# A change to a kernel

A Trainium2 kernel in raw Bass. Each change is traced through the code before it is run; then its result is given, and at the end why.

## The inputs

From the reference program:

~~~python
kernel_name = 'mk_xattn_seq_d1_seqx_r4_8824ba'
_drawn_inputs = setup_inputs
def setup_inputs(seed: int=0):
    np.random.seed(seed)
    _w = jnp.asarray
    def _rec_inputs():
        import jax
        import jax.numpy as jnp
        _rk = jax.random.key(seed)
        x = -0.000719 + 1.001 * jax.random.normal(jax.random.fold_in(_rk, 1), (8, 512, 320), jnp.float32)
        _lenS = 512 - jax.random.randint(jax.random.fold_in(_rk, 7), (8,), 0, max(1, 512 // 4) + 1, jnp.int32)
        _lenS2 = 64 - jax.random.randint(jax.random.fold_in(_rk, 8), (8,), 0, max(1, 64 // 4) + 1, jnp.int32)
        _ctx_2048P = jax.random.normal(jax.random.fold_in(_rk, 11), (8, 16, 512), jnp.float32)
        _ctx_2048c = jax.random.dirichlet(jax.random.fold_in(_rk, 511), 0.3 * jnp.ones((16,), jnp.float32), (8, 64))
        _ctx_2048t = jnp.einsum('bsk,bkd->bsd', _ctx_2048c, _ctx_2048P)
        _ctx_2048t = _ctx_2048t * jax.lax.rsqrt(jnp.mean(jnp.square(_ctx_2048t)) + 1e-12) * 0.953939
        ctx_2048 = 0.00257118 + 0.99863 * (_ctx_2048t + 0.3 * jax.random.normal(jax.random.fold_in(_rk, 611), (8, 64, 512), jnp.float32))
        fside_S_0 = jax.random.uniform(jax.random.fold_in(_rk, 12), (512,), jnp.float32, 0.0, 0.999706)
        return (x, ctx_2048, fside_S_0)
    x, ctx_2048, fside_S_0 = _rec_inputs()
    def _L0_xattn_setup():
        import jax, jax.numpy as jnp
        import numpy as np
        HEADS = 20
        NUM_TOKENS = 4
        IP_SCALE = 1.0
        SEM_SCALE = 0.5
        RESCALE = 1.0
        EPS = 1e-12
        def _l2norm(x, axis=-1):
            n = jnp.sqrt(jnp.sum(x * x, axis=axis, keepdims=True))
            return x / jnp.maximum(n, EPS)
        key = jax.random.key(seed)
        ks = jax.random.split(key, 10)
        B, S, C = (2, 256, 320)
        T, E = (81, 512)
        inp = {'hidden_states': jax.random.normal(ks[0], (B, S, C), jnp.float32), 'encoder_hidden_states': jax.random.normal(ks[1], (B, T, E), jnp.float32), 'spatial_mask': jax.random.uniform(ks[2], (S,), jnp.float32), 'W_q': jax.random.normal(ks[3], (C, C), jnp.float32) * C ** (-0.5), 'W_k': jax.random.normal(ks[4], (E, C), jnp.float32) * E ** (-0.5), 'W_v': jax.random.normal(ks[5], (E, C), jnp.float32) * E ** (-0.5), 'W_k_ip': jax.random.normal(ks[6], (E, C), jnp.float32) * E ** (-0.5), 'W_v_ip': jax.random.normal(ks[7], (E, C), jnp.float32) * E ** (-0.5), 'W_out': jax.random.normal(ks[8], (C, C), jnp.float32) * C ** (-0.5), 'b_out': jnp.zeros((C,), jnp.float32)}
        return inp
    _L0_xattn_all = _L0_xattn_setup()
    _L0_xattn_in = {k: v for k, v in _L0_xattn_all.items() if k in ('W_q', 'W_k', 'W_v', 'W_k_ip', 'W_v_ip', 'W_out', 'b_out')}
    del _L0_xattn_all
    return {'x': x, 'ctx_2048': ctx_2048, 'fside_S_0': fside_S_0, 'L0_xattn_W_q': _L0_xattn_in['W_q'], 'L0_xattn_W_k': _L0_xattn_in['W_k'], 'L0_xattn_W_v': _L0_xattn_in['W_v'], 'L0_xattn_W_k_ip': _L0_xattn_in['W_k_ip'], 'L0_xattn_W_v_ip': _L0_xattn_in['W_v_ip'], 'L0_xattn_W_out': _L0_xattn_in['W_out'], 'L0_xattn_b_out': _L0_xattn_in['b_out']}
def setup_inputs(seed=0):
    import zlib
    import numpy as np
    out = dict(_drawn_inputs(seed))
    spreads = {'L0_xattn_b_out': (0.0, 0.1)}
    factors = {}
    for name, (base, spread) in spreads.items():
        noise = np.random.default_rng([zlib.crc32(name.encode()), seed]).standard_normal(out[name].shape)
        drawn = base * np.exp(spread * noise) if base else spread * noise
        out[name] = jnp.asarray(drawn.astype(out[name].dtype))
    for name, factor in factors.items():
        out[name] = (out[name] * factor).astype(out[name].dtype)
    return out
~~~

## The kernel

This version passes the check below. Parts that the changes do not touch are left out, as marked.

~~~python
import math
from contextlib import ExitStack
import concourse.bass as bass
from concourse import mybir
F32 = mybir.dt.float32
F32R = mybir.dt.float32r
ALU = mybir.AluOpType
ACT = mybir.ActivationFunctionType
AX_X = mybir.AxisListType.X
P = 128
HEADS = 20
NIP = 4
SEM_SCALE = 0.5
EPS = 1e-12
GROUP = 4
DMA = 16
def xattn_kernel(nc, x, ctx_tokens, ip_mask, w_q, w_k, w_v, w_k_ip, w_v_ip, w_out, b_out, out):
    B, S, C = x.shape
    _, TOK, E = ctx_tokens.shape
    T = TOK - NIP
    D = C // HEADS
    SCALE = D ** -0.5
    TILES = S // P
    HALVES = TILES // 2
    HALF = 2 * P
    GROUPS = HEADS // GROUP
    UNITS = TILES * GROUPS
    GROWS = GROUP * D
    EC = E // P
    QC = -(-C // P)
    QROWS = [min(P, C - P * m) for m in range(QC)]
    PAIRS = B // 2
    NDIF = NIP - 1
    TABW = T + NDIF + D + 1
    FINW = NDIF + D + 1
    ALL_UNITS, ALL_TILES, ALL_HALVES = B * UNITS, B * TILES, B * HALVES
    XRING, YRING, SRING, ARING = 5, TILES, TILES, TILES
    ERING, TRING = 5, 4
    SLEAD, LEAD, TLEAD = 4, 3, 2
    HPC = P // D
    IPCOLS = HEADS * NDIF
    MASK_COL, ONE_COL = C + IPCOLS, C + IPCOLS + QC
    OUT_ROWS = ONE_COL + 1 - 2 * P
    KM_STEPS, GV_STEPS = GROUPS, 6
    SINGLE = ALL_TILES - TILES
    POST = [(t, 2) for t in range(0, SINGLE, 2)] + [(t, 1) for t in range(SINGLE, ALL_TILES)]
    assert TOK * 2 == P and C == 2 * P + 64 and GROWS * 2 == P and B == 8 and TILES == 4
    assert ONE_COL + 1 == QC * P
    es = ExitStack()
    with es:
        def sb(name, shape, dt=F32):
            return es.enter_context(nc.sbuf_tensor(name, shape, dt))
        def pb(name, shape):
            return es.enter_context(nc.psum_tensor(name, shape, F32))
        def sem(name):
            return es.enter_context(nc.semaphore(name))
        place_ctx = sb("place_ctx", [P, PAIRS * E])
        place_w = sb("place_w", [P, 4 * EC * C])
        place_ctxT = sb("place_ctxT", [P, 2 * EC * B * TOK])
        place_wq = sb("place_wq", [P, QC * C])
        place_used = {}
        def again(place, *shape):
            start = place_used.get(place.name, 0)
            place_used[place.name] = start + math.prod(shape)
            names = "abc"[:len(shape)]
            return place[:, start:start + math.prod(shape)].rearrange(
                f"p ({' '.join(names)}) -> p {' '.join(names)}", **dict(zip(names, shape)))
# ... lines 68 to 77 left out
        mask_sb = sb("mask_sb", [P, TILES])
# ... lines 79 to 96 left out
        u_nat = again(place_ctxT, B, C)
# ... lines 98 to 114 left out
        quad = sb("quad", [P, TILES, HEADS])
        sip = sb("sip", [P, SRING, HEADS, NDIF])
        fin = sb("fin", [P, TILES, HEADS, FINW])
        guard = again(place_ctxT, TILES, HEADS)
        quadc = again(place_ctxT, TILES, HEADS)
        rsum = again(place_ctxT, TILES, HEADS)
        lnq = again(place_ctxT, TILES, HEADS)
        rnorm = again(place_ctxT, TILES, HEADS)
        semn = again(place_wq, TILES, HEADS, NDIF)
        fused = again(place_wq, TILES, HEADS, NIP)
        ipmax = again(place_ctxT, TILES, HEADS)
        ipd = again(place_wq, TILES, HEADS, NIP)
        ipe = again(place_ctxT, TILES, HEADS, NIP)
        ipsum = again(place_ctxT, TILES, HEADS)
        iprec = again(place_ctxT, TILES, HEADS)
        ipw = sb("ipw", [P, TILES, HEADS])
        mixed = sb("mixed", [P, ARING, QC * P])
        attnT = sb("attnT", [P, QC * P], F32R)
        attnT_low = sb("attnT_low", [P, QC * P], F32R)
        y_sb = again(place_w, YRING, C)
        sc_ps = pb("sc_ps", [P, 2, 512])
        et_ps = pb("et_ps", [P, 2, 512])
        gv_ps = pb("gv_ps", [P, 2, 512])
        mi_ps = pb("mi_ps", [P, 2, 512])
        BANKS = [sc_ps[:, 0, :], sc_ps[:, 1, :], et_ps[:, 0, :], et_ps[:, 1, :], gv_ps[:, 0, :], gv_ps[:, 1, :]]
        in_ctx, in_wk, in_wq, in_wv = [sem(f"in_ctx{q}") for q in range(PAIRS)], sem("in_wk"), sem("in_wq"), sem("in_wv")
        in_wkip, in_wvip, in_wo, in_ip = sem("in_wkip"), sem("in_wvip"), sem("in_wo"), sem("in_ip")
        in_mask = sem("in_mask")
        in_x = [sem(f"in_x{n}") for n in range(XRING)]
        y_stored = [sem(f"y_stored{n}") for n in range(YRING)]
        consts_step, ident_made, consts_made, zeros_made = (
            sem("consts_step"), sem("ident_made"), sem("consts_made"), sem("zeros_made"))
        pre_ctxT, pre_k, pre_v, pre_ipn, pre_g, pre_vip, pre_u = (
# ... lines 148 to 166 left out
        scores_done, max_done, exp_done = sem("scores_done"), sem("max_done"), sem("exp_done")
        eT_done, eT_copied = sem("eT_done"), sem("eT_copied")
        gv_done, quad_done, fin_copied = sem("gv_done"), sem("quad_done"), sem("fin_copied")
        guard_made, quadc_made, rsum_made = sem("guard_made"), sem("quadc_made"), sem("rsum_made")
        lnq_made = sem("lnq_made")
        rnorm_made, semn_made, fused_made = sem("rnorm_made"), sem("semn_made"), sem("fused_made")
        attn_made, ipmax_made, ipd_made, ipe_made = (
            sem("attn_made"), sem("ipmax_made"), sem("ipd_made"), sem("ipe_made"))
        ipsum_made, iprec_made, ipw_made, pip_made = (
            sem("ipsum_made"), sem("iprec_made"), sem("ipw_made"), sem("pip_made"))
        attnT_done, attnT_hi, attnT_lo, out_done, y_made = (
            sem("attnT_done"), sem("attnT_hi"), sem("attnT_lo"), sem("out_done"), sem("y_made"))
        last_done, last_hi, last_lo = sem("last_done"), sem("last_hi"), sem("last_lo")
        LAST_ATTN, LAST_IP, LAST_OUT = BANKS[0], BANKS[1][:, 0:P], BANKS[2][:, 0:C]
        last_attnT, last_attnT_low = xh[:].rearrange("p c t -> p (c t)"), xl[:].rearrange("p c t -> p (c t)")
        out_t = out.rearrange("b (t p) c -> (b t) p c", p=P)
        def x_half(half):
            return x.rearrange("b (h t p) c -> (b h) p t c", p=P, t=2)[half]
        def q_lo_at(m, half):
            return q_lo, m + 1 if half == 0 else QC + half
        def q_copied_at(m, half):
            return q_copied, (QC - 1) * (half - 1) + m + 1
        def q_split_at(m, half):
            return q_split, (QC - 1) * (half - 1) + m + 1
        def post_at(u, after):
            for g, (t, n) in enumerate(POST):
                if GROUPS * (t + n) + after == u:
                    return g
            return None
        def ring(g):
            t, n = POST[g]
            return slice(t % TILES, t % TILES + n)
        def post_of(t):
            return t // 2 if t < SINGLE else SINGLE // 2 + t - SINGLE
        HALF_UNITS = UNITS // HALVES
        MISC = {}
        for h in range(ALL_HALVES):
            if h + 1 < ALL_HALVES:
                for n, hu in enumerate((0, 3, 5)):
                    MISC[HALF_UNITS * h + hu] = ("q", n, h + 1)
            if h + 2 < ALL_HALVES:
                for n, hu in enumerate((7, 8)):
                    MISC[HALF_UNITS * h + hu] = ("x", n, h + 2)
        for t in range(0, SINGLE, 2):
            at = HALF_UNITS * (t // 2 + 1) + 9
            MISC[at], MISC[at + 2] = ("at", 0, t), ("o", 0, t)
            at += 5 if t + 2 < SINGLE else 3
            MISC[at], MISC[at + 2] = ("at", 0, t + 1), ("o", 0, t + 1)
        for t, at in zip(range(SINGLE, ALL_TILES - 1), (5, 9, 14)):
            MISC[ALL_UNITS - HALF_UNITS + at], MISC[ALL_UNITS - HALF_UNITS + at + 2] = ("at", 0, t), ("o", 0, t)
        def misc_task(u):
            return MISC.get(u, ("", 0, 0))
        MISC_ORDER = [("x", 0, 0), ("x", 1, 0), ("q", 0, 0), ("q", 1, 0), ("q", 2, 0), ("v", 0, 0), ("x", 0, 1), ("x", 1, 1)]
        MISC_ORDER += [misc_task(u) for u in range(ALL_UNITS + UNITS) if misc_task(u)[0]]
        def misc_bank(task):
            return MISC_ORDER.index(task) % 2
        def bank_released(task):
            at = MISC_ORDER.index(task) - 2
            if at < 0:
                return None
            kind, n, index = MISC_ORDER[at]
            by_pool = kind == "q" and index > 0 and n < QC - 1
            return {"x": (xT_lo, 2 * index + n + 1), "q": q_copied_at(n, index) if by_pool else q_lo_at(n, index), "v": (v_copied, PAIRS),
                    "at": (attnT_lo, index + 1), "o": (y_made, index + 1)}[kind]
        K_BANKS, U_BANKS = (5, 4, 3), (3, 4, 5, 3, 4)
        def u_batch(u):
            b, s = divmod(u, UNITS)
            return b if s == 12 and b < B else None
        block = es.enter_context(nc.Block())
        @block.sync
        def _(sp):
            for q in range(PAIRS):
                sp.dma_start(ctx_nat[:, q, :], ctx_tokens.rearrange("(q b) t e -> q (b t) e", b=2)[q]).then_inc(in_ctx[q], DMA)
                if q == 0:
                    sp.dma_start(ip_nat[:], ctx_tokens[:, T:TOK, :]).then_inc(in_ip, DMA)
            sp.dma_start(x_nat[:, 0], x_half(0)).then_inc(in_x[0], DMA)
            sp.dma_start(wv, w_v.rearrange("(c p) n -> p c n", p=P)).then_inc(in_wv, DMA)
            sp.dma_start(wk, w_k.rearrange("(c p) n -> p c n", p=P)).then_inc(in_wk, DMA)
            sp.dma_start(wkip, w_k_ip.rearrange("(c p) n -> p c n", p=P)).then_inc(in_wkip, DMA)
            def load_square(nat, w, loaded, copies):
                sp.dma_start(nat[:, 0:QC - 1], w[0:2 * P, :].rearrange("(c p) n -> p c n", p=P)).then_inc(loaded, DMA)
                for row in copies:
                    sp.dma_start(nat[row:row + 64, QC - 1], w[2 * P:C, :]).then_inc(loaded, DMA)
            load_square(wq_nat, w_q, in_wq, (0, 64))
            sp.dma_start(wvip, w_v_ip.rearrange("(c p) n -> p c n", p=P)).then_inc(in_wvip, DMA)
            load_square(wo, w_out, in_wo, (0,))
            sp.dma_start(mask_sb[:], ip_mask.rearrange("(t p) -> p t", p=P)).then_inc(in_mask, DMA)
            for half in range(1, XRING):
                sp.dma_start(x_nat[:, half], x_half(half)).then_inc(in_x[half], DMA)
            def place_u(b):
                for m in range(2):
                    r, blk = 24 * (b % 4) + (B if b < 4 else 0), 2 * m + b // 4
                    sp.dma_start(u_nat[64 + 24 * m:88 + 24 * m, b], u_sb[r:r + 24, blk]).then_inc(u_placed[b], DMA)
                sp.dma_start(u_nat[112:124, b], u_sb[B + 12 * b:B + 12 * b + 12, 4]).then_inc(u_placed[b], DMA)
                for m in range(QC):
                    sp.dma_start(u_nat[124 + m:125 + m, b], u_sb[b:b + 1, 2 * m]).then_inc(u_placed[b], DMA)
            sp.wait_ge(u_copied, 5)
            place_u(0)
            sp.dma_start(u_nat[0:64], w_out[2 * P:C, :].unsqueeze(1).to_broadcast([64, B, C])).then_inc(u_shared, DMA)
            sp.dma_start(u_nat[127:128], b_out.rearrange("(a b c) -> a b c", a=1, b=1).to_broadcast([1, B, C])).then_inc(u_shared, DMA)
            for t in range(ALL_TILES):
                sp.wait_ge(y_made, t + 1)
                sp.dma_start(out_t[t], y_sb[:, t % YRING]).then_inc(y_stored[t % YRING], DMA)
                half = t // 2 + XRING
                if t % 2 == 1 and half < ALL_HALVES:
                    sp.dma_start(x_nat[:, half % XRING], x_half(half)).then_inc(in_x[half % XRING], DMA)
                if t % TILES == 0 and t // TILES + 1 < B:
                    place_u(t // TILES + 1)
            for s in range(YRING):
                sp.wait_ge(y_stored[s], DMA * B)
        @block.gpsimd
        def _(pool):
# ... lines 279 to 306 left out
            def km_step(b, c):
                g.tensor_tensor(
                    km[:, b % 2, c].rearrange("p s (j t) -> p s j t", t=TOK),
                    ktok[:, :, c, TOK * b:TOK * b + TOK].unsqueeze(2).to_broadcast([P, 2, GROUP, TOK]),
                    group_mask[:].unsqueeze(1).unsqueeze(3).to_broadcast([P, 2, GROUP, TOK]),
                    ALU.mult).then_inc(km_made, 1)
# ... lines 313 to 343 left out
            def builds(t, part):
                b, s = divmod(t, TILES)
                if b + 1 >= B:
                    return
                k = 2 * s + part
                if k == 0 and b == 0:
                    pool.wait_ge(v_copied, PAIRS)
                if k == 0 and b > 0:
                    pool.wait_ge(scores_done, UNITS * b)
                    pool.wait_ge(gv_done, UNITS * b)
                for c in ((0,), (1,), (2,), (3,), (4,), (), (), ())[k]:
                    km_step(b + 1, c)
                if k == 5:
                    pool.wait_ge(fused_made, t // 2)
                    pool.sem_inc(pool_turn, 1)
                if k == 6:
                    pool.wait_ge(ipd_made, t // 2)
                    pool.sem_inc(pool_turn, 1)
                if k == 7:
                    pool.wait_ge(pip_made, t // 2)
                    pool.sem_inc(pool_turn, 1)
                for n in ((), (), (), (), (), (0, 1), (2, 3), (4, 5))[k]:
                    tab_step(b + 1, n)
            def split_q(half, m):
# ... lines 368 to 377 left out
                pool.sem_inc(q_split, 1)
            def normalize(g):
                n, tiles = POST[g][1], ring(g)
                pool.wait_ge(rsum_made, g + 1)
                nc.gpsimd.tensor_tensor(
                    mixed[:, tiles, 0:C].rearrange("p t (h d) -> p t h d", d=D), fin[:, tiles, :, NDIF:NDIF + D],
                    rsum[:, tiles].unsqueeze(3).to_broadcast([P, n, HEADS, D]), ALU.mult).then_inc(attn_made, 1)
            def fuse(g):
                n, tiles = POST[g][1], ring(g)
                pool.wait_ge(rnorm_made, g + 1)
                nc.gpsimd.tensor_tensor(semn[:, tiles], fin[:, tiles, :, 0:NDIF],
                                        rnorm[:, tiles].unsqueeze(3).to_broadcast([P, n, HEADS, NDIF]), ALU.mult).then_inc(semn_made, 1)
                pool.wait_ge(semn_made, g + 1)
                nc.gpsimd.tensor_tensor(fused[:, tiles, :, 0:NDIF], semn[:, tiles], sip[:, tiles], ALU.add).then_inc(fused_made, 1)
            def centre(g):
                n, tiles = POST[g][1], ring(g)
                pool.wait_ge(ipmax_made, g + 1)
                nc.gpsimd.tensor_tensor(ipd[:, tiles], fused[:, tiles], ipmax[:, tiles].unsqueeze(3).to_broadcast([P, n, HEADS, NIP]),
                                        ALU.subtract).then_inc(ipd_made, 1)
            def weigh(g):
                (t, n), tiles = POST[g], ring(g)
                pool.wait_ge(iprec_made, g + 1)
                pool.sem_inc(pool_turn, 1)
                nc.gpsimd.tensor_tensor(ipw[:, tiles], iprec[:, tiles],
                                        mask_sb[:, t % TILES:t % TILES + n].unsqueeze(2).to_broadcast([P, n, HEADS]),
                                        ALU.mult).then_inc(ipw_made, 1)
                pool.wait_ge(ipw_made, g + 1)
                nc.gpsimd.tensor_tensor(
                    mixed[:, tiles, C:C + IPCOLS].rearrange("p t (h n) -> p t h n", n=NDIF), ipe[:, tiles, :, 0:NDIF],
                    ipw[:, tiles].unsqueeze(3).to_broadcast([P, n, HEADS, NDIF]), ALU.mult).then_inc(pip_made, 1)
            def half(h):
                before = h > 0
                builds(2 * h, 0)
                split_q(h + 1, 0)
                if before:
                    normalize(h - 1)
                    fuse(h - 1)
                builds(2 * h, 1)
                if before:
                    centre(h - 1)
                split_q(h + 1, 1)
                builds(2 * h + 1, 0)
                if before:
                    weigh(h - 1)
                builds(2 * h + 1, 1)
            for h in range(SINGLE // 2 + 1):
                half(h)
            for g in range(SINGLE // 2, len(POST)):
                normalize(g)
                if g > SINGLE // 2:
                    weigh(g - 1)
                fuse(g)
                centre(g)
            weigh(len(POST) - 1)
        @block.scalar
        def _(act):
            nc.scalar.preload_act_table_set("natural_log_exp_and_others")
            def x_hi(half, n):
                act.wait_ge(xT_done, 2 * half + n + 1)
                ps = mi_ps[:, misc_bank(("x", n, half)), :]
                if n == 0:
                    nc.scalar.copy(xh[:, 0:2, :], ps.rearrange("p (c t) -> p c t", c=2)).then_inc(xT_hi, 1)
                else:
                    nc.scalar.copy(xh[0:64, 2, :], ps[64:P, 0:HALF]).then_inc(xT_hi, 1)
            def copy_q(half, m):
                act.wait_ge(q_done, QC * half + m + 1)
                if half > 1:
                    act.wait_ge(*q_split_at(m, half - 1))
                nc.scalar.copy(q_full[:, m, :], mi_ps[:, misc_bank(("q", m, half)), 0:HALF]).then_inc(q_copied, 1)
            def q_high(half, m):
                act.wait_ge(q_done, QC * half + m + 1)
                ps = mi_ps[:, misc_bank(("q", m, half)), :]
                for a in range(QROWS[m] // 64):
                    last = nc.scalar.copy(qs[0:64, half % 2, 2 * m + a, :], ps[64 * a:64 * a + 64, 0:HALF])
                last.then_inc(q_hi, 1)
            def exps(u):
                slot, bank = u % ERING, u % 2
                act.wait_ge(max_done, u + 1)
                for j in range(GROUP):
                    last = nc.scalar.activation(e_sb[:, slot, TOK * j:TOK * j + T], sc_ps[:, bank, TOK * j:TOK * j + T],
                                                ACT.Exp, bias=negmax[:, slot, j:j + 1])
                last.then_inc(exp_done, 1)
            def copy_fin(u):
                t, c = divmod(u, GROUPS)
                act.wait_ge(quad_done, u + 1)
                ps = gv_ps[:, u % 2, 0:GROUP * TABW].rearrange("p (h w) -> p h w", w=TABW)
                nc.scalar.copy(fin[:, t % TILES, GROUP * c:GROUP * c + GROUP, :], ps[:, :, T:TABW]).then_inc(fin_copied, 1)
            def copy_eT(u):
                act.wait_ge(eT_done, u + 1)
                nc.scalar.copy(eT[:, u % TRING, :], et_ps[:, u % 2, 0:2 * P]).then_inc(eT_copied, 1)
            for q in range(PAIRS):
                if q % 2 == 0:
                    act.wait_ge(pre_ctxT, q + 1)
                    nc.scalar.copy(ctxT[:, :, P * q:P * q + P],
                                   BANKS[q].rearrange("p (c t) -> p c t", c=EC)).then_inc(ctxT_act, 1)
                else:
                    act.wait_ge(ctxT_dve, q // 2 + 1)
                nc.scalar.copy(ctxM[:, :, P * q:P * q + P].rearrange("p c (b t) -> p c b t", t=TOK)[:, :, :, 0:T],
                               BANKS[q].rearrange("p (c b t) -> p c b t", b=2, t=TOK)[:, :, :, 0:T]).then_inc(ctxM_text, 1)
# ... lines 477 to 502 left out
            exps(1)
            act.wait_ge(pre_v, PAIRS)
            nc.scalar.copy(v_sb[:, PAIRS - 1, :], mi_ps[:, 1, 0:C]).then_inc(v_copied, 1)
            x_hi(1, 0)
            x_hi(1, 1)
            copy_eT(0)
            for n in range(5):
                rows = 96 + B * (n % 2 == 0)
                act.wait_ge(pre_u, n + 1)
                nc.scalar.copy(u_sb[0:rows, n], BANKS[U_BANKS[n]][0:rows, 0:C]).then_inc(u_copied, 1)
            exps(2)
            copy_eT(1)
            def slot(u):
                norm, ip = post_at(u, 3), post_at(u, 5)
                if 0 <= u - 2 < ALL_UNITS:
                    copy_fin(u - 2)
                kind, m, index = misc_task(u - 1)
                if kind == "x":
                    x_hi(index, m)
                if kind == "q" and m < QC - 1:
                    copy_q(index, m)
                if kind == "q" and m == QC - 1:
                    q_high(index, m)
                if kind == "at":
                    act.wait_ge(attnT_done, index + 1)
                    nc.scalar.copy(attnT[:], mi_ps[:, misc_bank(("at", 0, index)), 0:QC * P]).then_inc(attnT_hi, 1)
                if norm is not None:
                    act.wait_ge(quadc_made, norm + 1)
                    nc.scalar.activation(lnq[:, ring(norm)], quadc[:, ring(norm)], ACT.Ln).then_inc(lnq_made, 1)
                if u + LEAD < ALL_UNITS:
                    exps(u + LEAD)
                if norm is not None:
                    act.wait_ge(lnq_made, norm + 1)
                    nc.scalar.activation(rnorm[:, ring(norm)], lnq[:, ring(norm)], ACT.Exp, scale=-0.5).then_inc(rnorm_made, 1)
                if u + TLEAD < ALL_UNITS:
                    copy_eT(u + TLEAD)
                if ip is not None:
                    act.wait_ge(ipd_made, ip + 1)
                    nc.scalar.activation(ipe[:, ring(ip)], ipd[:, ring(ip)], ACT.Exp).then_inc(ipe_made, 1)
                b = u_batch(u)
                if b is not None:
                    act.wait_ge(u_shared, 2 * DMA)
                    act.wait_ge(u_placed[b], 6 * DMA)
                    nc.scalar.copy(u_all[0:OUT_ROWS, b, 0], u_nat[0:OUT_ROWS, b]).then_inc(u_hi_made, 1)
            for u in range(ALL_UNITS + GROUPS + 1):
                slot(u)
            act.wait_ge(last_done, 1)
            nc.scalar.copy(last_attnT[:, 0:2 * P], LAST_ATTN[:, 0:2 * P]).then_inc(last_hi, 1)
            act.wait_ge(last_done, 2)
            nc.scalar.copy(last_attnT[:, 2 * P:3 * P], LAST_IP).then_inc(last_hi, 1)
        @block.vector
        def _(dve):
            v = nc.vector
            v.memset(tab[:], 0.0).then_inc(zeros_made, 1)
            def x_low(half, n):
                dve.wait_ge(xT_hi, 2 * half + n + 1)
                ps = mi_ps[:, misc_bank(("x", n, half)), :]
                if n == 0:
                    v.tensor_tensor(xl[:], ps.rearrange("p (c t) -> p c t", c=2), xh[:, 0:2, :].bitcast(F32),
                                    ALU.subtract).then_inc(xT_lo, 1)
                else:
                    v.tensor_tensor(xh[64:P, 2, :], ps[64:P, 0:HALF], xh[0:64, 2, :].bitcast(F32),
                                    ALU.subtract).then_inc(xT_lo, 1)
            def q_low(half, m):
                dve.wait_ge(q_hi, q_lo_at(m, half)[1])
# ... lines 568 to 573 left out
                else:
                    c = GROUPS - 1
                    v.tensor_tensor(q_rest[64:P], ps[0:64, 0:HALF], qs[0:64, half % 2, c, :].bitcast(F32),
                                    ALU.subtract).then_inc(q_rested, 1)
                    dve.wait_ge(q_rested, half + 1)
                    last = v.tensor_tensor(qs[64:P, half % 2, c, :], ps[64:P, 0:HALF], q_rest[64:P], ALU.add)
                last.then_inc(q_lo, 1)
            def maxima(u):
                t, c = divmod(u, GROUPS)
                dve.wait_ge(scores_done, u + 1)
                ps = sc_ps[:, u % 2, 0:GROUP * TOK].rearrange("p (h t) -> p h t", t=TOK)
                v.tensor_copy(sip[:, t % SRING, GROUP * c:GROUP * c + GROUP, :], ps[:, :, T:T + NDIF])
                v.tensor_reduce(negmax[:, u % ERING, :], ps[:, :, 0:T], AX_X, ALU.max, negate=True).then_inc(max_done, 1)
            def quadratic(u):
                t, c = divmod(u, GROUPS)
                dve.wait_ge(gv_done, u + 1)
                for j in range(GROUP):
                    h = GROUP * c + j
                    last = v.tensor_tensor_reduce(
                        out=junk[:, u % 2, j, 0:T], in0=gv_ps[:, u % 2, TABW * j:TABW * j + T],
                        in1=e_sb[:, u % ERING, TOK * j:TOK * j + T], scale=1.0, scalar=0.0,
                        op0=ALU.mult, op1=ALU.add, accum_out=quad[:, t % TILES, h:h + 1])
                last.then_inc(quad_done, 1)
            dve.wait_ge(in_ip, DMA)
            v.tensor_tensor_reduce(out=ip_sq[:], in0=ip_nat[:], in1=ip_nat[:], scale=1.0, scalar=0.0,
                                   op0=ALU.mult, op1=ALU.add, accum_out=ip_ss[:]).then_inc(ip_step, 1)
            dve.wait_ge(ip_step, 1)
            v.tensor_scalar(ip_ssc[:], ip_ss[:], EPS * EPS, None, ALU.max).then_inc(ip_step, 1)
# ... lines 602 to 630 left out
            v.tensor_tensor(ip_dif[:, :, :, 0:NDIF], by_batch[:, :, :, T:T + NDIF],
                            by_batch[:, :, :, TOK - 1:TOK].to_broadcast([P, EC, B, NDIF]), ALU.subtract)
            v.tensor_copy(ip_dif[:, :, :, NDIF:NIP], by_batch[:, :, :, TOK - 1:TOK]).then_inc(ip_dif_made, 1)
            dve.wait_ge(wo_hi_made, 1)
            v.tensor_tensor(wo_parts[:, 1], wo[:, 0:2], wo_parts[:, 0].bitcast(F32), ALU.subtract).then_inc(wo_lo_made, 1)
            for m in range(QC):
                for a in range(QROWS[m] // 64):
                    for half in range(2):
                        c = 2 * m + a
                        dve.wait_ge(k_hi, 2 * c + 2)
                        v.scalar_tensor_tensor(out=ktok[64 * half:64 * half + 64, 1, c, :],
                                               in0=BANKS[K_BANKS[m]][64 * a:64 * a + 64, :], scalar=SCALE,
                                               in1=ktok[64 * half:64 * half + 64, 0, c, :].bitcast(F32),
                                               op0=ALU.mult, op1=ALU.subtract).then_inc(k_lo, 1)
                if m == 1:
                    q_low(0, 0)
# ... lines 647 to 651 left out
            for m in range(QC):
# ... lines 653 to 656 left out
                v.tensor_tensor(
                    vip_bd[0:rows, m, B:B + B * hp * NDIF].rearrange("p (b h n) -> p b h n", h=hp, n=NDIF),
                    vip[:, :, 0:NDIF].unsqueeze(2).to_broadcast([rows, B, hp, NDIF]),
                    head_of_row[0:rows, 0:hp].unsqueeze(1).unsqueeze(3).to_broadcast([rows, B, hp, NDIF]),
                    ALU.mult).then_inc(vip_made, 1)
            x_low(1, 0)
            x_low(1, 1)
            maxima(2)
            def attnT_lows(t):
                dve.wait_ge(attnT_hi, t + 1)
                v.tensor_tensor(attnT_low[:], mi_ps[:, misc_bank(("at", 0, t)), 0:QC * P], attnT[:].bitcast(F32),
                                ALU.subtract).then_inc(attnT_lo, 1)
            def add_residual(product, t):
                dve.wait_ge(out_done, t + 1)
                if t >= YRING:
                    dve.wait_ge(y_stored[t % YRING], DMA * (t // YRING))
                v.tensor_tensor(y_sb[:, t % YRING], product, x_nat[:, t // 2 % XRING, t % 2], ALU.add).then_inc(y_made, 1)
            def slot(u):
                ended, top, spread, whole = (post_at(u, after) for after in (2, 4, 6, 7))
                if u + LEAD < ALL_UNITS:
                    maxima(u + LEAD)
                if spread is not None:
                    dve.wait_ge(ipe_made, spread + 1)
                    v.tensor_reduce(ipsum[:, ring(spread)], ipe[:, ring(spread)], AX_X, ALU.add).then_inc(ipsum_made, 1)
                if ended is not None:
                    t, n = POST[ended]
                    dve.wait_ge(fin_copied, GROUPS * (t + n))
                    ssum = fin[:, ring(ended), :, FINW - 1]
                    v.scalar_tensor_tensor(out=guard[:, ring(ended)], in0=ssum, scalar=EPS * EPS, in1=ssum,
                                           op0=ALU.mult, op1=ALU.mult).then_inc(guard_made, 1)
                if whole is not None:
                    dve.wait_ge(ipsum_made, whole + 1)
                    v.reciprocal(iprec[:, ring(whole)], ipsum[:, ring(whole)]).then_inc(iprec_made, 1)
                if ended is not None:
                    dve.wait_ge(guard_made, ended + 1)
                    v.tensor_tensor(quadc[:, ring(ended)], quad[:, ring(ended)], guard[:, ring(ended)], ALU.max).then_inc(quadc_made, 1)
                    v.reciprocal(rsum[:, ring(ended)], ssum).then_inc(rsum_made, 1)
                kind, m, index = misc_task(u - 2)
                if kind == "o":
                    add_residual(mi_ps[:, misc_bank(("o", 0, index)), 0:C], index)
                kind, m, index = misc_task(u - 1)
                if kind == "x" and m == 1:
                    x_low(index, m)
                if 0 <= u - 1 < ALL_UNITS:
                    quadratic(u - 1)
                if top is not None:
                    dve.wait_ge(fused_made, top + 1)
                    v.tensor_reduce(ipmax[:, ring(top)], fused[:, ring(top)], AX_X, ALU.max).then_inc(ipmax_made, 1)
                if kind == "x" and m == 0:
                    x_low(index, m)
                if kind == "q" and m == QC - 1:
                    q_low(index, m)
                b = u_batch(u - 1)
                if b is not None:
                    dve.wait_ge(u_hi_made, b + 1)
                    v.tensor_tensor(u_all[0:OUT_ROWS, b, 1], u_nat[0:OUT_ROWS, b], u_all[0:OUT_ROWS, b, 0].bitcast(F32),
                                    ALU.subtract).then_inc(u_lo_made, 1)
                if kind == "at":
                    attnT_lows(index)
            for u in range(ALL_UNITS + 2 * GROUPS - 2):
                slot(u)
            dve.wait_ge(last_hi, 1)
            v.tensor_tensor(last_attnT_low[:, 0:2 * P], LAST_ATTN[:, 0:2 * P], last_attnT[:, 0:2 * P].bitcast(F32),
                            ALU.subtract).then_inc(last_lo, 1)
            slot(ALL_UNITS + 2 * GROUPS - 2)
            dve.wait_ge(last_hi, 2)
            v.tensor_tensor(last_attnT_low[:, 2 * P:3 * P], LAST_IP, last_attnT[:, 2 * P:3 * P].bitcast(F32),
                            ALU.subtract).then_inc(last_lo, 1)
            add_residual(LAST_OUT, ALL_TILES - 1)
        @block.tensor
        def _(pe):
            mm, tr = nc.tensor.matmul, nc.tensor.transpose
            def x_transposes(half, n):
                slot = half % XRING
                if n == 0:
                    pe.wait_ge(in_x[slot], DMA * (half // XRING + 1))
                before = bank_released(("x", n, half))
                if before:
                    pe.wait_ge(*before)
                ps = mi_ps[:, misc_bank(("x", n, half)), :]
# ... lines 737 to 775 left out
            def e_transposes(u):
                pe.wait_ge(exp_done, u + 1)
                if u >= 2:
                    pe.wait_ge(eT_copied, u - 1)
                for r in range(2):
                    last = tr(et_ps[:, u % 2, P * r:P * r + P], e_sb[:, u % ERING, P * r:P * r + P], ident[:])
                last.then_inc(eT_done, 1)
            def table_products(u):
                c, b = u % GROUPS, u // UNITS
                pe.wait_ge(eT_copied, u + 1)
                if u >= 2:
                    pe.wait_ge(fin_copied, u - 1)
                if u % UNITS == 0:
                    pe.wait_ge(tab_made, GV_STEPS * (b + 1))
                for r in range(2):
                    h = GROUP * c + 2 * r
                    last = mm(gv_ps[:, u % 2, 2 * TABW * r:2 * TABW * r + 2 * TABW], eT[:, u % TRING, P * r:P * r + P],
                              tab[:, b % 2, h:h + 2, :].rearrange("p h w -> p (h w)"), start=True, stop=True)
                last.then_inc(gv_done, 1)
            def attn_transposes(t):
                pe.wait_ge(attn_made, post_of(t) + 1)
                pe.wait_ge(pip_made, post_of(t) + 1)
                before = bank_released(("at", 0, t))
                if before:
                    pe.wait_ge(*before)
                ps = mi_ps[:, misc_bank(("at", 0, t)), :]
                for c in range(QC):
                    last = tr(ps[:, P * c:P * c + P], mixed[:, t % ARING, P * c:P * c + P], ident[:])
                last.then_inc(attnT_done, 1)
            def out_steps(b, high, low):
                steps = [(high[:, P * c:P * c + P], wo_parts[:, n, c, :]) for c in range(2) for n in range(2)]
                steps += [(low[:, P * c:P * c + P], wo_parts[:, 0, c, :]) for c in range(2)]
                high2, low2 = high[0:OUT_ROWS, 2 * P:3 * P], low[0:OUT_ROWS, 2 * P:3 * P]
                steps += [(high2, u_all[0:OUT_ROWS, b, 0, :]), (high2, u_all[0:OUT_ROWS, b, 1, :]),
                          (low2, u_all[0:OUT_ROWS, b, 0, :])]
                return steps
            def out_project(t, part):
                ps = mi_ps[:, misc_bank(("o", 0, t)), 0:C]
                if part == 0:
                    pe.wait_ge(attnT_lo, t + 1)
                    before = bank_released(("o", 0, t))
                    if before:
                        pe.wait_ge(*before)
                steps = out_steps(t // TILES, attnT, attnT_low)
                for n in (range(5) if part == 0 else range(5, len(steps))):
                    last = mm(ps, steps[n][0], steps[n][1], start=n == 0, stop=n == len(steps) - 1)
                if part == 1:
                    last.then_inc(out_done, 1)
            def last_attn_transposes():
                pe.wait_ge(attn_made, len(POST))
                for c in range(2):
                    last = tr(LAST_ATTN[:, P * c:P * c + P], mixed[:, (ALL_TILES - 1) % ARING, P * c:P * c + P], ident[:])
                last.then_inc(last_done, 1)
            def last_products():
                steps = out_steps(B - 1, last_attnT, last_attnT_low)
                pe.wait_ge(last_lo, 1)
                for k in range(len(steps) - 3):
                    mm(LAST_OUT, steps[k][0], steps[k][1], start=k == 0, stop=False)
                pe.wait_ge(pip_made, len(POST))
                tr(LAST_IP, mixed[:, (ALL_TILES - 1) % ARING, 2 * P:3 * P], ident[:]).then_inc(last_done, 1)
                pe.wait_ge(last_lo, 2)
                for k in range(len(steps) - 3, len(steps)):
                    last = mm(LAST_OUT, steps[k][0], steps[k][1], start=False, stop=k == len(steps) - 1)
                last.then_inc(out_done, 1)
            pe.wait_ge(ident_made, 1)
            for q in range(PAIRS):
                pe.wait_ge(in_ctx[q], DMA)
                for c in range(EC):
                    last = tr(BANKS[q][:, P * c:P * c + P], ctx_nat[:, q, P * c:P * c + P], ident[:])
                last.then_inc(pre_ctxT, 1)
            pe.wait_ge(ipn_made, 1)
            for c in range(EC):
                last = tr(BANKS[5][:, 32 * c:32 * c + 32], ipn[:, P * c:P * c + P], ident[0:B * NIP, 0:B * NIP])
            last.then_inc(pre_ipn, 1)
            x_transposes(0, 0)
            x_transposes(0, 1)
# ... lines 852 to 859 left out
            def v_product(q, bank):
                tokens = slice(P * q, P * q + P)
                steps = [(cc[:, c, tokens], ww[:, c, :]) for cc, ww in ((ctx_hi, wv_hi), (ctx_lo, wv_hi), (ctx_hi, wv_lo))
                         for c in range(EC)]
                for n, (cc, ww) in enumerate(steps):
                    if q == 0 and n == EC:
                        pe.wait_ge(ctx_lo_made, 1)
                    if q == 0 and n == 2 * EC:
                        pe.wait_ge(wv_lo_made, 1)
                    last = mm(bank[:, 0:C], cc, ww, start=n == 0, stop=n == len(steps) - 1)
                last.then_inc(pre_v, 1)
# ... lines 871 to 912 left out
            pe.wait_ge(in_wo, 2 * DMA)
            pe.wait_ge(k_lo, 2 * GROUPS)
            for n in range(5):
                m, part = (n // 2, n % 2) if n < 4 else (2, 0)
# ... lines 917 to 920 left out
                mm(BANKS[U_BANKS[n]][0:rows, 0:C], vip_bd[0:QROWS[m], m, first:first + rows], wo[0:QROWS[m], m, :],
                   start=True, stop=True).then_inc(pre_u, 1)
                if n == 2:
                    scores(2)
# ... lines 925 to 927 left out
            def slot(u):
                if u + TLEAD < ALL_UNITS:
                    e_transposes(u + TLEAD)
                if u + SLEAD < ALL_UNITS:
                    scores(u + SLEAD)
                kind, n, index = misc_task(u - 1)
                if kind == "o":
                    if index == 0:
                        pe.wait_ge(wo_lo_made, 1)
                    if index % TILES == 0:
                        pe.wait_ge(u_lo_made, index // TILES + 1)
                    out_project(index, 1)
                kind, n, index = misc_task(u)
                early = (kind, n) == ("x", 1)
                if early and u < ALL_UNITS:
                    table_products(u)
                if kind == "x":
                    x_transposes(index, n)
                if kind == "q":
                    q_project(index, n)
                if kind == "at":
                    attn_transposes(index)
                if kind == "o":
                    if index == 0:
                        pe.wait_ge(wo_lo_made, 1)
                    out_project(index, 0)
                if not early and u < ALL_UNITS:
                    table_products(u)
            for u in range(ALL_UNITS + 2 * GROUPS - 2):
                if u == ALL_UNITS + GROUPS + 1:
                    last_attn_transposes()
                slot(u)
            last_products()
_INS = ["x", "ctx_2048", "fside_S_0", "L0_xattn_W_q", "L0_xattn_W_k", "L0_xattn_W_v",
        "L0_xattn_W_k_ip", "L0_xattn_W_v_ip", "L0_xattn_W_out", "L0_xattn_b_out"]
def kernel(**inputs):
    import numpy as _np
    import concourse.bacc as _bacc
    from concourse.bass_utils import run_bass_kernel_spmd as _run
    nc = _bacc.Bacc("TRN2", target_bir_lowering=False, num_devices=1)
    arrays, args = {}, []
    for name in _INS:
        a = _np.ascontiguousarray(inputs[name])
        arrays[f"in_{name}"] = a
        args.append(nc.dram_tensor(f"in_{name}", a.shape, mybir.dt.from_np(a.dtype), kind="ExternalInput").ap())
    out = nc.dram_tensor("out", inputs["x"].shape, F32, kind="ExternalOutput").ap()
# ... lines 974 to 978 left out
~~~

## The check

Each version is built for the chip and then run in the instruction-level simulator with its race detector on. The run must end, and the outputs must be finite and agree with the reference within bounds. A version can fail by a data race, a semaphore race, a deadlock, NaN or inf, wrong values, a read of memory that it has not written, or a refusal by the build. The simulator fills memory that was never written with NaN and refuses most reads of bytes that still belong to an earlier tile. The race detector takes semaphore waits and drains, with what follows from them, as order. Queue order serves between TensorE's matmuls and transposes, except in the row-tile case below; on another engine it does not order a compute instruction's write after an earlier compute instruction's read, whatever the distance. It also counts as data races, when nothing orders them, two engines on one PSUM bank and 32-partition quadrant, reads included; two matmuls from different row tiles of one tiling mode into one bank and quadrant; and two Pool instructions in which different Q7 cores both read or both write the same 16 partitions, the cores being counted from each operand's start partition. A wait on an engine's compute instruction covers its earlier compute instructions. Most reads of SBUF or PSUM bytes last written under another tensor's name are refused, padding included.

## Change 1, to the kernel above

~~~diff
--- before.py
+++ after.py
@@ -44,6 +44,7 @@
     KM_STEPS, GV_STEPS = GROUPS, 6
     SINGLE = ALL_TILES - TILES
     POST = [(t, 2) for t in range(0, SINGLE, 2)] + [(t, 1) for t in range(SINGLE, ALL_TILES)]
+    PLAIN = len(POST) - 2
     assert TOK * 2 == P and C == 2 * P + 64 and GROWS * 2 == P and B == 8 and TILES == 4
     assert ONE_COL + 1 == QC * P
     es = ExitStack()
@@ -132,6 +133,7 @@
         attnT = sb("attnT", [P, QC * P], F32R)
         attnT_low = sb("attnT_low", [P, QC * P], F32R)
         y_sb = again(place_w, YRING, C)
+        last_ip = again(place_w, P)
         sc_ps = pb("sc_ps", [P, 2, 512])
         et_ps = pb("et_ps", [P, 2, 512])
         gv_ps = pb("gv_ps", [P, 2, 512])
@@ -176,6 +178,7 @@
             sem("ipsum_made"), sem("iprec_made"), sem("ipw_made"), sem("pip_made"))
         attnT_done, attnT_hi, attnT_lo, out_done, y_made = (
             sem("attnT_done"), sem("attnT_hi"), sem("attnT_lo"), sem("out_done"), sem("y_made"))
+        end_step = sem("end_step")
         last_done, last_hi, last_lo = sem("last_done"), sem("last_hi"), sem("last_lo")
         LAST_ATTN, LAST_IP, LAST_OUT = BANKS[0], BANKS[1][:, 0:P], BANKS[2][:, 0:C]
         last_attnT, last_attnT_low = xh[:].rearrange("p c t -> p (c t)"), xl[:].rearrange("p c t -> p (c t)")
@@ -190,7 +193,7 @@
             return q_split, (QC - 1) * (half - 1) + m + 1
         def post_at(u, after):
             for g, (t, n) in enumerate(POST):
-                if GROUPS * (t + n) + after == u:
+                if GROUPS * (t + n) + after == u and g < PLAIN:
                     return g
             return None
         def ring(g):
@@ -212,8 +215,8 @@
             MISC[at], MISC[at + 2] = ("at", 0, t), ("o", 0, t)
             at += 5 if t + 2 < SINGLE else 3
             MISC[at], MISC[at + 2] = ("at", 0, t + 1), ("o", 0, t + 1)
-        for t, at in zip(range(SINGLE, ALL_TILES - 1), (5, 9, 14)):
-            MISC[ALL_UNITS - HALF_UNITS + at], MISC[ALL_UNITS - HALF_UNITS + at + 2] = ("at", 0, t), ("o", 0, t)
+        for t, at, after in zip(range(SINGLE, ALL_TILES - 1), (4, 7, 10), (2, 1, 1)):
+            MISC[ALL_UNITS - HALF_UNITS + at], MISC[ALL_UNITS - HALF_UNITS + at + after] = ("at", 0, t), ("o", 0, t)
         def misc_task(u):
             return MISC.get(u, ("", 0, 0))
         MISC_ORDER = [("x", 0, 0), ("x", 1, 0), ("q", 0, 0), ("q", 1, 0), ("q", 2, 0), ("v", 0, 0), ("x", 0, 1), ("x", 1, 1)]
@@ -422,13 +425,14 @@
                 builds(2 * h + 1, 1)
             for h in range(SINGLE // 2 + 1):
                 half(h)
-            for g in range(SINGLE // 2, len(POST)):
+            for g in range(SINGLE // 2, PLAIN):
                 normalize(g)
                 if g > SINGLE // 2:
                     weigh(g - 1)
                 fuse(g)
                 centre(g)
-            weigh(len(POST) - 1)
+            normalize(PLAIN)
+            normalize(PLAIN + 1)
         @block.scalar
         def _(act):
             nc.scalar.preload_act_table_set("natural_log_exp_and_others")
@@ -544,12 +548,26 @@
                     act.wait_ge(u_shared, 2 * DMA)
                     act.wait_ge(u_placed[b], 6 * DMA)
                     nc.scalar.copy(u_all[0:OUT_ROWS, b, 0], u_nat[0:OUT_ROWS, b]).then_inc(u_hi_made, 1)
-            for u in range(ALL_UNITS + GROUPS + 1):
+            def norms(g):
+                act.wait_ge(quadc_made, g + 1)
+                nc.scalar.activation(lnq[:, ring(g)], quadc[:, ring(g)], ACT.Ln).then_inc(lnq_made, 1)
+                act.wait_ge(lnq_made, g + 1)
+                nc.scalar.activation(rnorm[:, ring(g)], lnq[:, ring(g)], ACT.Exp, scale=-0.5).then_inc(rnorm_made, 1)
+            def weights(g):
+                act.wait_ge(ipd_made, g + 1)
+                nc.scalar.activation(ipe[:, ring(g)], ipd[:, ring(g)], ACT.Exp).then_inc(ipe_made, 1)
+            for u in range(ALL_UNITS + 2):
                 slot(u)
+                if u == ALL_UNITS - 2:
+                    norms(PLAIN)
+                if u == ALL_UNITS - 1:
+                    weights(PLAIN)
+            norms(PLAIN + 1)
+            weights(PLAIN + 1)
             act.wait_ge(last_done, 1)
             nc.scalar.copy(last_attnT[:, 0:2 * P], LAST_ATTN[:, 0:2 * P]).then_inc(last_hi, 1)
             act.wait_ge(last_done, 2)
-            nc.scalar.copy(last_attnT[:, 2 * P:3 * P], LAST_IP).then_inc(last_hi, 1)
+            nc.scalar.copy(last_ip[:], LAST_IP).then_inc(last_hi, 1)
         @block.vector
         def _(dve):
             v = nc.vector
@@ -673,6 +691,10 @@
                 v.tensor_tensor(y_sb[:, t % YRING], product, x_nat[:, t // 2 % XRING, t % 2], ALU.add).then_inc(y_made, 1)
             def slot(u):
                 ended, top, spread, whole = (post_at(u, after) for after in (2, 4, 6, 7))
+                if spread == PLAIN - 1:
+                    spread = None
+                if whole == PLAIN - 1:
+                    whole = None
                 if u + LEAD < ALL_UNITS:
                     maxima(u + LEAD)
                 if spread is not None:
@@ -713,15 +735,57 @@
                                     ALU.subtract).then_inc(u_lo_made, 1)
                 if kind == "at":
                     attnT_lows(index)
-            for u in range(ALL_UNITS + 2 * GROUPS - 2):
+            def clamp(g):
+                t = POST[g][0]
+                dve.wait_ge(fin_copied, GROUPS * (t + 1))
+                ssum = fin[:, ring(g), :, FINW - 1]
+                v.scalar_tensor_tensor(out=guard[:, ring(g)], in0=ssum, scalar=EPS * EPS, in1=ssum,
+                                       op0=ALU.mult, op1=ALU.mult).then_inc(guard_made, 1)
+                dve.wait_ge(guard_made, g + 1)
+                v.tensor_tensor(quadc[:, ring(g)], quad[:, ring(g)], guard[:, ring(g)], ALU.max).then_inc(quadc_made, 1)
+                v.reciprocal(rsum[:, ring(g)], ssum).then_inc(rsum_made, 1)
+            def centre(g):
+                tiles, steps = ring(g), 3 * (g - PLAIN)
+                dve.wait_ge(rnorm_made, g + 1)
+                v.tensor_tensor(semn[:, tiles], fin[:, tiles, :, 0:NDIF],
+                                rnorm[:, tiles].unsqueeze(3).to_broadcast([P, 1, HEADS, NDIF]), ALU.mult).then_inc(end_step, 1)
+                dve.wait_ge(end_step, steps + 1)
+                v.tensor_tensor(fused[:, tiles, :, 0:NDIF], semn[:, tiles], sip[:, tiles], ALU.add).then_inc(end_step, 1)
+                dve.wait_ge(end_step, steps + 2)
+                v.tensor_reduce(ipmax[:, tiles], fused[:, tiles], AX_X, ALU.max).then_inc(end_step, 1)
+                dve.wait_ge(end_step, steps + 3)
+                v.tensor_tensor(ipd[:, tiles], fused[:, tiles], ipmax[:, tiles].unsqueeze(3).to_broadcast([P, 1, HEADS, NIP]),
+                                ALU.subtract).then_inc(ipd_made, 1)
+            def weigh(g):
+                t = POST[g][0]
+                dve.wait_ge(ipe_made, g + 1)
+                v.tensor_reduce(ipsum[:, ring(g)], ipe[:, ring(g)], AX_X, ALU.add).then_inc(ipsum_made, 1)
+                dve.wait_ge(ipsum_made, g + 1)
+                v.reciprocal(iprec[:, ring(g)], ipsum[:, ring(g)]).then_inc(iprec_made, 1)
+                dve.wait_ge(iprec_made, g + 1)
+                v.scalar_tensor_tensor(
+                    out=mixed[:, t % ARING, C:C + IPCOLS].rearrange("p (h n) -> p h n", n=NDIF), in0=ipe[:, t % TILES, :, 0:NDIF],
+                    scalar=mask_sb[:, t % TILES:t % TILES + 1], in1=iprec[:, t % TILES].unsqueeze(2).to_broadcast([P, HEADS, NDIF]),
+                    op0=ALU.mult, op1=ALU.mult).then_inc(pip_made, 1)
+            for u in range(ALL_UNITS + 1):
                 slot(u)
+                if u == ALL_UNITS - 4:
+                    weigh(PLAIN - 1)
+                if u == ALL_UNITS - 3:
+                    clamp(PLAIN)
+                if u == ALL_UNITS - 2:
+                    centre(PLAIN)
+                if u == ALL_UNITS - 1:
+                    weigh(PLAIN)
+            clamp(PLAIN + 1)
+            attnT_lows(ALL_TILES - 2)
+            centre(PLAIN + 1)
+            weigh(PLAIN + 1)
             dve.wait_ge(last_hi, 1)
             v.tensor_tensor(last_attnT_low[:, 0:2 * P], LAST_ATTN[:, 0:2 * P], last_attnT[:, 0:2 * P].bitcast(F32),
                             ALU.subtract).then_inc(last_lo, 1)
-            slot(ALL_UNITS + 2 * GROUPS - 2)
-            dve.wait_ge(last_hi, 2)
-            v.tensor_tensor(last_attnT_low[:, 2 * P:3 * P], LAST_IP, last_attnT[:, 2 * P:3 * P].bitcast(F32),
-                            ALU.subtract).then_inc(last_lo, 1)
+            for t in (ALL_TILES - 3, ALL_TILES - 2):
+                add_residual(mi_ps[:, misc_bank(("o", 0, t)), 0:C], t)
             add_residual(LAST_OUT, ALL_TILES - 1)
         @block.tensor
         def _(pe):
@@ -828,15 +892,16 @@
                 last.then_inc(last_done, 1)
             def last_products():
                 steps = out_steps(B - 1, last_attnT, last_attnT_low)
-                pe.wait_ge(last_lo, 1)
-                for k in range(len(steps) - 3):
+                pe.wait_ge(last_hi, 1)
+                for k in range(4):
                     mm(LAST_OUT, steps[k][0], steps[k][1], start=k == 0, stop=False)
                 pe.wait_ge(pip_made, len(POST))
                 tr(LAST_IP, mixed[:, (ALL_TILES - 1) % ARING, 2 * P:3 * P], ident[:]).then_inc(last_done, 1)
-                pe.wait_ge(last_lo, 2)
-                for k in range(len(steps) - 3, len(steps)):
-                    last = mm(LAST_OUT, steps[k][0], steps[k][1], start=False, stop=k == len(steps) - 1)
-                last.then_inc(out_done, 1)
+                pe.wait_ge(last_lo, 1)
+                for k in range(4, 6):
+                    mm(LAST_OUT, steps[k][0], steps[k][1], start=False, stop=False)
+                pe.wait_ge(last_hi, 2)
+                mm(LAST_OUT, last_ip[0:OUT_ROWS], u_nat[0:OUT_ROWS, B - 1], start=False, stop=True).then_inc(out_done, 1)
             pe.wait_ge(ident_made, 1)
             for q in range(PAIRS):
                 pe.wait_ge(in_ctx[q], DMA)
@@ -938,7 +1003,7 @@
                         pe.wait_ge(u_lo_made, index // TILES + 1)
                     out_project(index, 1)
                 kind, n, index = misc_task(u)
-                early = (kind, n) == ("x", 1)
+                early = (kind, n) == ("x", 1) or u == ALL_UNITS - 1
                 if early and u < ALL_UNITS:
                     table_products(u)
                 if kind == "x":
@@ -953,10 +1018,10 @@
                     out_project(index, 0)
                 if not early and u < ALL_UNITS:
                     table_products(u)
-            for u in range(ALL_UNITS + 2 * GROUPS - 2):
-                if u == ALL_UNITS + GROUPS + 1:
-                    last_attn_transposes()
+            for u in range(ALL_UNITS + 2):
                 slot(u)
+            last_attn_transposes()
+            slot(ALL_UNITS + 2)
             last_products()
 _INS = ["x", "ctx_2048", "fside_S_0", "L0_xattn_W_q", "L0_xattn_W_k", "L0_xattn_W_v",
         "L0_xattn_W_k_ip", "L0_xattn_W_v_ip", "L0_xattn_W_out", "L0_xattn_b_out"]
~~~

### Trace

1. The diff, hunk by hunk.
- `PLAIN = len(POST) - 2` is new.
- `last_ip` is 128 fp32 columns of `place_w`; `end_step` is a new semaphore.
- `post_at` drops groups from `PLAIN` on.
- The last singles' `MISC` places move from (5, 9, 14) with +2 to (4, 7, 10) with +2, +1, +1.
- Pool stops after group 15 except for two `normalize` calls, and the final `weigh` goes.
- Scalar runs 162 slots plus `norms` and `weights`, and the last IP copy goes to `last_ip`.
- Vector gains `clamp`, `centre` and `weigh`, nulls `spread` and `whole` for group 15, and runs 161 slots.
- Tensor reorders `last_products`, runs `table_products(159)` early, and runs slots 0..161, the last transposes, then slot 162.

2. Numbers. S = 512, so TILES = 4, UNITS = 20, HALF_UNITS = 10, ALL_UNITS = 160, ALL_TILES = 32, SINGLE = 28. POST holds 14 pairs (g 0..13) and singles g = 14..17 for tiles 28..31. PLAIN = 16. `post_at` now answers up to g = 15, with 5(t+n) = 150.

3. The `MISC` table, first trip of the pair loop: t = 0 gives at = 19, so "at 0" is at 19 and "o 0" at 21. Adding 5 gives "at 1" at 24 and "o 1" at 26. The last trip is t = 26: at = 10·14 + 9 = 149, so "at 26" is at 149 and "o 26" at 151. Here `t + 2 < SINGLE` is 28 < 28, false, so 3 is added: "at 27" at 152, "o 27" at 154. The singles start from ALL_UNITS - HALF_UNITS = 150. Before the change they took 155/157, 159/161 and 164/166. Now they take 154/156, 157/158 and 160/161.

4. Key 154 is therefore written twice. `MISC[at], MISC[at + 2]` sets it to ("o", 0, 27), and the later loop sets it to ("at", 0, 28). A dict keeps the last value, so ("o", 0, 27) vanishes. Is tile 27 projected elsewhere? Tensor calls `out_project` only for `kind == "o"` from `misc_task`, and `last_products` handles tile 31. Vector's explicit residuals are for tiles 29, 30 and 31. Nothing produces tile 27's result.

5. Would the build stop on it? `MISC_ORDER.index` raises only when asked for a missing task. `misc_bank(("o", 0, 27))` would be asked only from a slot that receives that task, and none does. `bank_released` indexes by position. The lookup does not stop the build.

6. The order near the end is o 26 (151), at 27 (152), at 28 (154), o 28 (156), at 29 (157), o 29 (158), at 30 (160), o 30 (161). Tensor by slot:
- Slot 154: `attn_transposes(28)` waits for `attn_made` and `pip_made` ≥ 15 and, two tasks back, o 26's `y_made` ≥ 27. Vector's slot 153 supplies the residual of tile 26.
- Slot 156: `out_project(28, 0)` waits for `attnT_lo` ≥ 29, and its release is at 27's `attnT_lo` ≥ 28. Vector's slot 155 runs `attnT_lows(28)`.
- Slot 157: `out_project(28, 1)` increments `out_done`. Tiles 0..26 gave 27, so the value is now 28, not 29.

7. Can an earlier wait or race get in first? `attnT` is rewritten for tile 28 in Scalar's slot 155. Vector's read of it for tile 27 is in its slot 153. Scalar's slot 155 begins with `copy_fin(153)`, waiting for `quad_done` ≥ 154, which Vector's slot 154 raises after that read. So the missing projection of tile 27 leaves no race there. Its banks close as well, by the waits in step 6.

8. Group 15's moved weights: Vector's `weigh(15)` follows slot 156 and waits for `ipe_made` ≥ 16. Scalar supplies it in slot 155 after `ipd_made` ≥ 16, from Pool's `centre(15)`, fed by `ipmax_made` in Vector's slot 154. This resolves. `pip_made` changes its incrementing engine, but `weigh(15)` follows Pool's `weigh(14)` through that same `ipd_made`, so increment 16 is ordered after 15. Tensor's slot 157 wait in `attn_transposes(29)`, `pip_made` ≥ 16, is met.

9. `clamp(16)` follows Vector's slot 157 and waits for `fin_copied` ≥ 155. Scalar's `copy_fin(154)` is in slot 156, needing `quad_done` ≥ 155 from Vector's slot 155. It resolves, so Vector enters slot 158.

10. Vector's slot 158: `misc_task(156)` is ("o", 0, 28), so `add_residual(..., 28)` runs `dve.wait_ge(out_done, t + 1)`, that is `out_done` ≥ 29. The value is 28. The next increment is the second part of `out_project(29, ...)` in Tensor's slot 159.

11. Tensor's slot 158 starts `out_project(29, 0)`, whose first wait is `attnT_lo` ≥ 30. Increment 30 is Vector's `attnT_lows(29)`, in Vector's slot 158 since `misc_task(157)` is "at 29". That call stands at the end of the slot, after the residual. Vector waits for `out_done` 29, Tensor waits for `attnT_lo` 30, and each is behind the other. Even past that, `bank_released(("o", 0, 29))` asks for `y_made` ≥ 29, with at most 28 residuals made. No other engine increments `out_done` or `attnT_lo` in the printed code.

12. The remaining places, briefly. `scalar_tensor_tensor` in `weigh` has SBUF operands and a [P, 1] scalar, a legal form. Dependent steps in `centre` each wait on `end_step`: 1, 2, 3 for group 16 and 4, 5, 6 for group 17. The last matmul pairs fp32 `last_ip` with fp32 `u_nat`, after `last_hi` ≥ 2; it is never reached. `place_w` has 5120 columns; some of its earlier claims lie in left-out lines, so its total cannot be formed. Any waits on `pool_turn` are also unseen, as are the rest of `kernel`, `q_low`, `q_project`, `scores`, `split_q`, `tab_step` and `x_transposes`. The Trainium skill ("TensorE: Matmul & The Clock Gate") states that matmuls complete in program order, so `out_done` cannot be raised ahead by reordering.

13. Weighing. The overwritten key 154 removes one increment of `out_done` on every schedule, and the resulting cycle between Vector's slot 158 and Tensor's slot 158 does not depend on timing. Missing values for tile 27 would be a second symptom, but the run should not end to show it. The forecast is a deadlock, with SP also left waiting for `y_made` ≥ 28. The residual doubt lies in unseen space use in `place_w`.

Verdict before the run: it deadlocks (chance of passing: 2 in 100).

### Result

The version deadlocked.

~~~text
DeadlockException: Deadlock detected!
simulate(): machine quiescent with 16 timeline(s) still parked — deadlock:
  Core 0: DVE waits for PE, PE waits for DVE.
  Core 0: DVE is stuck at I-4677 (E
~~~

## Trying a fix

Steps 4, 10 and 11 hold: key 154 loses `("o", 0, 27)`; DVE waits for PE on `out_done` 29, PE for DVE on `attnT_lo` 30. The message is cut at I-4677. Key 155 is free. A related miscount: slot 160 already adds tile 29's residual, so the explicit repeat goes.

~~~diff
--- before.py
+++ after.py
@@ -216,5 +216,5 @@
             at += 5 if t + 2 < SINGLE else 3
             MISC[at], MISC[at + 2] = ("at", 0, t + 1), ("o", 0, t + 1)
-        for t, at, after in zip(range(SINGLE, ALL_TILES - 1), (4, 7, 10), (2, 1, 1)):
+        for t, at, after in zip(range(SINGLE, ALL_TILES - 1), (5, 7, 10), (1, 1, 1)):
             MISC[ALL_UNITS - HALF_UNITS + at], MISC[ALL_UNITS - HALF_UNITS + at + after] = ("at", 0, t), ("o", 0, t)
         def misc_task(u):
@@ -785,6 +785,5 @@
             v.tensor_tensor(last_attnT_low[:, 0:2 * P], LAST_ATTN[:, 0:2 * P], last_attnT[:, 0:2 * P].bitcast(F32),
                             ALU.subtract).then_inc(last_lo, 1)
-            for t in (ALL_TILES - 3, ALL_TILES - 2):
-                add_residual(mi_ps[:, misc_bank(("o", 0, t)), 0:C], t)
+            add_residual(mi_ps[:, misc_bank(("o", 0, ALL_TILES - 2)), 0:C], ALL_TILES - 2)
             add_residual(LAST_OUT, ALL_TILES - 1)
         @block.tensor
~~~

Tasks then stand at 154, 155, 156, 157, 158, 160 and 161 without collision, and `out_done` and `y_made` each reach 32. Tile 28's transpose at 155 follows both parts of tile 27's projection. Slot 160 supplies `y_made` 30 before `out_project(30, 0)`. The tighter spacing and the tail, now reached for the first time, closed in the printed waits. Doubt remains over the space `last_ip` takes in `place_w` and over left-out lines. A pass is likely. Chance of passing: 85 in 100.

The patched version passed the check.

The run confirms that both hunks together pass in the simulator; the patched version was not run on a chip. The patch cures the fault, since tile 27 is projected again. It gives up one slot of the distance between tile 28's transposes and its projection. By the printed waits, tile 27's projection could instead move to the free key 153; no run tried that. No run tested the residual hunk alone, so its need rests on the code.

## Why change 1 failed

The rule is in the code: a dict keeps the last value stored under a key, and `out_done` counts projections, so a lost task leaves every later wait on that count one short. Before the change the singles began one key past the pair loop's last entry.

A chip would hang too, since increment 29 comes only from tile 29's projection, which stands behind Tensor's wait.

The trace in hindsight. Steps 4, 10 and 11 decided it, and they hold. Step 4 lists the explicit residuals for tiles 29, 30 and 31 but overlooks that Vector's loop already adds tile 29's; no run reached that repeat, and the patched version lacks it. The open doubt about `place_w` is settled as far as the build and simulator go, since the patched version keeps `last_ip` there and passes. Step 12 left any unprinted `pool_turn` waits and the omitted functions open; the forecast did not rest on them.

To carry over. When a change shifts entries of a schedule kept in a dict, list the keys that every filling loop writes near the seam and check for an overwrite, then compare each counting semaphore's waits with the tasks that remain.
